# A change to a kernel

A Trainium2 kernel in raw Bass. Each change is traced through the code before it is run; then its result is given, and at the end why.

## The inputs

From the reference program:

~~~python
kernel_name = 'mk_seq_preln_d2_jaxref_r8_5ddeb3'
~~~

The reference program's inputs, by name, type and shape:

~~~text
L0_attn_hidden_states: float32 [2, 1024, 128]
L0_attn_q_w: float32 [128, 128]
L0_attn_k_w: float32 [128, 128]
L0_attn_v_w: float32 [128, 128]
L0_attn_b_w: float32 [128, 4]
L0_attn_qc_w: float32 [128, 1, 4]
L0_attn_kc_w: float32 [128, 1, 4]
L0_attn_vc_w: float32 [128, 1, 4]
L0_attn_fir_w1: float32 [128, 1, 1]
L0_attn_fir_w3: float32 [128, 1, 3]
L0_attn_fir_w7: float32 [128, 1, 7]
L0_attn_fir_w31: float32 [128, 1, 31]
L0_attn_mlp_w1: float32 [224, 128]
L0_attn_mlp_b1: float32 [128]
L0_attn_mlp_w2: float32 [128, 24]
L0_attn_mlp_b2: float32 [24]
L0_attn_gate_log_temp: float32 [4]
L0_attn_onorm_w: float32 [32]
L0_attn_o_w: float32 [128, 128]
L0_ffn_router_w: float32 [8, 128]
L0_ffn_router_b: float32 [8]
L0_ffn_gate_w: float32 [8, 512, 128]
L0_ffn_up_w: float32 [8, 512, 128]
L0_ffn_down_w: float32 [8, 128, 512]
L1_attn_Wq: float32 [128, 128]
L1_attn_bq: float32 [128]
L1_attn_Wk: float32 [128, 128]
L1_attn_bk: float32 [128]
L1_attn_Wv: float32 [128, 128]
L1_attn_bv: float32 [128]
L1_attn_Wo: float32 [128, 128]
L1_attn_bo: float32 [128]
L1_ffn_Wr: float32 [8, 128]
L1_ffn_W1: float32 [8, 128, 512]
L1_ffn_b1: float32 [8, 512]
L1_ffn_Wo: float32 [512, 128]
L1_ffn_bo: float32 [128]
L1_ffn_gamma: float32 [128]
L1_ffn_beta: float32 [128]
~~~

## The kernel

This version passes the check below. Parts that the changes do not touch are left out, as marked.

~~~python
import numpy as np
import concourse.bass as bass
import concourse.mybir as mybir
from concourse.alu_op_type import AluOpType as ALU
F32 = mybir.dt.float32
BF16 = mybir.dt.bfloat16
F16 = mybir.dt.float16
I32 = mybir.dt.int32
ACT = mybir.ActivationFunctionType
X = mybir.AxisListType.X
P = 128
B, L, D = 2, 1024, 128
T = B * L
NT = T // P
NTB = L // P
BLK = 512
NB = T // BLK
TPB = BLK // P
# ... lines 19 to 30 left out
        at = self.top
# ... lines 32 to 34 left out
    def cut(self, at, shape, dtype=F32):
# ... lines 36 to 45 left out
    def on(self, instruction, by=1):
# ... lines 47 to 49 left out
class Core:
    def __init__(self, nc):
        self.nc, self.mem, self.named = nc, {}, {}
        self.pe, self.dve, self.act, self.pool, self.sp = nc.tensor, nc.vector, nc.scalar, nc.gpsimd, nc.sync
        self.own_dve, self.own_act, self.own_pool = (Count(nc, "own_" + n) for n in ("dve", "act", "pool"))
        self.loads = Count(nc, "loads")
        self.psum = nc.alloc_psum_tensor("psum", [P, 8, BLK], F32)
# ... lines 57 to 71 left out
    def sb(self, name, shape, dtype=F32):
        self.mem[name] = self.arena.take(shape, dtype)
        return self.mem[name]
    def load(self, name, source, shape, dtype=F32):
        self.loads.on(self.sp.dma_start(self.sb(name, shape, dtype)[:], source), 16)
def dve_step(c, instruction):
    c.own_dve.on(instruction)
    c.dve.wait_ge(c.own_dve.sem, c.own_dve.n)
# ... lines 80 to 86 left out
def norm_roots(c, eps):
# ... lines 88 to 91 left out
    dve_step(c, dve.reciprocal(rs[:], rs[:]))
def norm_rows(c, x, n):
    mv, rs, xn = c.mem["mv"], c.mem["rs"], c.mem["xn"]
    for t in range(n * TPB, (n + 1) * TPB):
        c.dve.tensor_scalar(xn[:, t, :], x[:, t, :], mv[:, t, 0:1], rs[:, t:t + 1],
                            ALU.subtract, ALU.mult).then_inc(c.sem("n_row"), 1)
def norm_pe(c, banks, blocks=range(NB)):
    pe, ps, k, xn, ident = c.pe, c.psum, c.turn, c.mem["xn"], c.mem["ident"]
    for b in blocks:
# ... lines 101 to 103 left out
        for j in range(TPB):
            mm = pe.transpose(ps[:, banks[b % len(banks)], j * P:(j + 1) * P], xn[:, TPB * b + j, :], ident[:])
        mm.then_inc(c.sem("n_turned"), 1)
def norm_act(c, banks, out_at, blocks=range(NB)):
    act, ps, k, rs = c.act, c.psum, c.turn, c.mem["rs"]
# ... lines 109 to 125 left out
def logits_pe(c, name, weights, blocks=range(NB)):
    pe, ps, S = c.pe, c.psum, c.sem
    tokens = c.mem["xnT"][:, 0:T].rearrange("p (t q i) -> p t q i", q=4, i=32)
# ... lines 129 to 135 left out
def route_pe(c, name, top):
    pe, ps, s, S = c.pe, c.psum, c.mem, c.sem
# ... lines 138 to 144 left out
    for t in range(NT):
        mm = pe.matmul(counts[:, (t + 1) * NE:], s["ones"][:], chosen[:, t, :].unsqueeze(1).broadcast_to([P, NT - t, NE]),
# ... lines 147 to 158 left out
def route_dve(c, name, bias, top):
    s, dve, own, ps, S = c.mem, c.dve, c.own_dve, c.psum, c.sem
# ... lines 161 to 166 left out
    lo, eq, pick, l1, l2, best = (s[v] for v in ("lo", "eq", "pick", "l1", "l2", "best"))
# ... lines 168 to 171 left out
    if bias is not None:
        dve_step(c, dve.tensor_tensor(lo[:], wide[:, :, 0:NE], bias[:].unsqueeze(1).broadcast_to([P, NT, NE]), ALU.add))
    else:
        lo = wide[:, :, 0:NE]
    over_experts = lambda v: v[:].unsqueeze(2).broadcast_to([P, NT, NE])
    order = s["order"][:].unsqueeze(1).broadcast_to([P, NT, NE])
    def largest(of, value, mask):
        dve_step(c, dve.tensor_reduce(value[:], of, X, ALU.max))
        dve_step(c, dve.tensor_tensor(eq[:], of, over_experts(value), ALU.is_equal))
# ... lines 181 to 187 left out
    else:
        masks.append(second)
        dve_step(c, largest(lo[:], l1, first))
        dve_step(c, dve.scalar_tensor_tensor(pick[:], first, -3e38, lo[:], ALU.mult, ALU.add))
        dve_step(c, largest(pick[:], l2, second))
# ... lines 193 to 195 left out
    before, count = ps[:, 3, 0:NT * NE].rearrange("p (t e) -> p t e", e=NE), ps[:, 3, NT * NE:(NT + 1) * NE]
# ... lines 197 to 199 left out
    dve_step(c, dve.tensor_tensor(below[:], s["lower"][:].rearrange("p (a b) -> p a b", b=NE),
                                  tiles[:].unsqueeze(1).broadcast_to([P, NE, NE]), ALU.mult))
# ... lines 202 to 204 left out
    dve_step(c, dve.scalar_tensor_tensor(row[:], begin[:].unsqueeze(1).broadcast_to([P, NT, NE]), float(P), before, ALU.mult, ALU.add))
# ... lines 206 to 214 left out
    groups = [slice(q, q + step) for q in range(0, TC, step)]
    for r in groups:
        dve.tensor_tensor(at_tile[:, r, :], tile_of[:, r].unsqueeze(2).broadcast_to([P, step, n]),
                          tiles_at.unsqueeze(1).broadcast_to([P, step, n]), ALU.is_equal).then_inc(S(name + "_tile"), 1)
    for r in groups:
        dve.tensor_tensor(at_lane[:, r, :], lane_of[:, r].unsqueeze(2).broadcast_to([P, step, P]),
                          lanes.unsqueeze(1).broadcast_to([P, step, P]), ALU.is_equal).then_inc(S(name + "_lane"), 1)
    after, owner, expert = s["after"], s["owner"], s["expert"]
    dve.wait_ge(c.loads.sem, c.loads.n)
    dve_step(c, dve.tensor_tensor(after[:], s["index"][:].unsqueeze(2).broadcast_to([1, n, NE]),
                                  end[0:1, :].unsqueeze(1).broadcast_to([1, n, NE]), ALU.is_ge))
# ... lines 226 to 240 left out
def route_pool(c, name, top):
    s, pool, S = c.mem, c.pool, c.sem
    n, step, values = width_of(top), 2 * TPB, s["values"]
    pool.wait_ge(S(name + "_values"), 1)
    for q in range(0, top * NT, step):
        r = slice(q, q + step)
        pool.wait_ge(S(name + "_tile"), q // step + 1)
        pool.tensor_tensor(s["carry"][:, r, :], s["at_tile"][:, r, :], values[:, r].unsqueeze(2).broadcast_to([P, step, n]),
                           ALU.mult).then_inc(S(name + "_carry"), 1)
def gates_dve(c, name):
# ... lines 251 to 254 left out
    dve_step(c, dve.reciprocal(g[:, 0, :], g1[:]))
# ... lines 256 to 265 left out
def experts_pe(c, name, top, gated):
    pe, ps, m, S = c.pe, c.psum, c.mem, c.sem
# ... lines 268 to 275 left out
    def inner(a, half, bank, done):
        for f in range(FC):
            at = slice(half * F + f * P, half * F + (f + 1) * P)
            mm = pe.matmul(ps[:, bank, f * P:(f + 1) * P], w[:, a.pair, at], xt[:, a.pair, :], start=True, stop=True)
# ... lines 280 to 283 left out
    for s in range(n + 2):
# ... lines 285 to 297 left out
        if d.there:
            ed = bass.ds(expert_of(c, pe, d.t), 1) if gated else slice(0, 1)
# ... lines 300 to 307 left out
def experts_dve(c, name, top, gated, x=None):
    dve, ps, m, S = c.dve, c.psum, c.mem, c.sem
# ... lines 310 to 314 left out
    for s in range(n + 2):
# ... lines 316 to 328 left out
        if u.there and not gated:
            eb = expert_of(c, dve, u.t)
            dve.wait_ge(up, u.t + 1)
            dve.tensor_tensor(sg[:, u.pair, :].rearrange("p (f t) -> p f t", t=P), ps[:, u.pair, :].rearrange("p (f t) -> p f t", t=P),
                              merged(m["e_bias"][:, bass.ds(eb, 1), :]).unsqueeze(2).broadcast_to([P, FC, P]), ALU.add).then_inc(hidden, 1)
# ... lines 334 to 338 left out
        if not gated and s in BIAS_STEPS:
            at = slice(BIAS_STEPS[s] * TPB, (BIAS_STEPS[s] + 1) * TPB)
            for of, by in ((c.mem["xn"], m["f1_bo"]), (x, m["f1_beta"])):
                c.own_dve.on(dve.tensor_tensor(of[:, at, :], of[:, at, :], by[:].unsqueeze(1).broadcast_to([P, TPB, D]), ALU.add))
def experts_act(c, name, top, gated):
    act, ps, m, S = c.act, c.psum, c.mem, c.sem
# ... lines 345 to 366 left out
def experts_pool(c, name, top, src, dst):
    pool, m, S = c.pool, c.mem, c.sem
# ... lines 369 to 372 left out
    pool.wait_ge(S(name + "_rows"), c.rows)
# ... lines 374 to 394 left out
def results_sp(c, name, top, rows):
    for k in range(SLOTS):
        c.sp.wait_ge(c.sem(f"{name}_stored{k}"), 16 * len(range(k, tiles_of(top), SLOTS)))
    for n in range(NB):
        for k in reversed(range(top)):
            back = rows[k * T:(k + 1) * T].rearrange("(p t) d -> p t d", p=P)[:, n * TPB:(n + 1) * TPB, :]
            c.sp.dma_start(c.mem["e_back"][:, k, n * TPB:(n + 1) * TPB, :], back).then_inc(c.sem(f"{name}_back{n}{k}"), 16)
def tables_sp(c, w, name, top):
    n, at = width_of(top), TABLES_AT
# ... lines 404 to 419 left out
def sorted_memory(c, w, top, up):
# ... lines 421 to 423 left out
    for name, shape in (("lo", [P, NT, NE]), ("wide", [P, NT, 32]), ("eq", [P, NT, NE]), ("best", [P, NT]),
                        ("pick", [P, NT, NE]), ("l1", [P, NT]), ("l2", [P, NT]), ("g1", [P, NT]),
# ... lines 426 to 431 left out
        c.sb(name, shape)
    for name, shape in (("first", [P, NT + 1, NE]), ("second", [P, NT, NE]), ("sel", [P, NT + 1, NE]), ("ones", [P, P]),
                        ("earlier_b", [P, P])):
        c.sb(name, shape, BF16)
    for name, shape in (("at_lane", [P, top * NT, P]), ("at_tile", [P, top * NT, n]), ("carry", [P, top * NT, n]),
                        ("values", [P, top * NT])):
        c.sb(name, shape, F16)
    c.sb("more", [P, NE], I32)
    c.sb("tiles", [P, NE], I32)
    c.sb("source", [P, n], I32)
    c.sb("signed", [P, n], I32)
    c.sb("target", [P, n], I32)
    c.sb("whole", [P, 2, top, NT], I32)
    c.sb("expert", [1, n], I32)
# ... lines 446 to 448 left out
def ffn0_memory(c, w):
    sorted_memory(c, w, 2, 2 * F)
    c.sb("e_down", [P, NE, F])
def xnt_block(c):
    return lambda b: c.mem["xnT"][:, b * BLK:(b + 1) * BLK]
def rows_out_sp(c, name, k, blocks):
    at = slice(blocks[0] * TPB, (blocks[-1] + 1) * TPB)
    c.sp.dma_start(c.rows_x[k].rearrange("(p t) d -> p t d", p=P)[:, at, :], c.mem["xn"][:, at, :]).then_inc(c.sem(name + "_rows"), 16)
def ffn0_sp(c, w):
# ... lines 458 to 462 left out
    c.weights, c.rows = 32, 16 * NB
# ... lines 464 to 466 left out
def ffn0_dve(c, x):
    dve, own, S = c.dve, c.own_dve, c.sem
# ... lines 469 to 476 left out
    for n in range(NB):
        at = slice(n * TPB, (n + 1) * TPB)
# ... lines 479 to 509 left out
def ffn1_memory(c, w):
# ... lines 511 to 513 left out
    c.sb("e_down", [P, 1, F])
    c.sb("f1_off", [P, NT])
    c.sb("e_bias", [P, NE, FC])
# ... lines 517 to 526 left out
def ffn1_dve(c, x):
    m, dve, own, S = c.mem, c.dve, c.own_dve, c.sem
    bc = lambda v, k: m[v][:].unsqueeze(1).broadcast_to([P, k, D])
    last = slice(3 * TPB, NT)
# ... lines 531 to 533 left out
    dve_step(c, dve.reciprocal(m["rs"][:, last], m["rs"][:, last]))
# ... lines 535 to 537 left out
    y, bn, mv, rs, off, back = m["xn"], m["bn"], m["mv"], m["rs"], m["f1_off"], m["e_back"][:, 0]
    dve.wait_ge(S("f1_rows"), c.rows)
    experts_dve(c, "f1", 1, False, x)
    m["f1_biased"] = own.n
    def statistics(n):
# ... lines 543 to 549 left out
        at = slice(n * TPB, (n + 1) * TPB)
        dve.tensor_scalar(rs[:, at], mv[:, at, 1], 1e-12, None, ALU.add).then_inc(S("f1_var"), 1)
    def scales(n):
        at = slice(n * TPB, (n + 1) * TPB)
        dve.wait_ge(S("f1_root"), n + 1)
        dve_step(c, dve.reciprocal(rs[:, at], rs[:, at]))
        dve.scalar_tensor_tensor(off[:, at], mv[:, at, 0], -1.0, rs[:, at], ALU.mult, ALU.mult).then_inc(S("f1_off"), 1)
    def finish(n):
        at = slice(n * TPB, (n + 1) * TPB)
# ... lines 559 to 574 left out
def ffn1_act(c):
    m, act, S = c.mem, c.act, c.sem
    y, back, rs, off = m["xn"], m["e_back"][:, 0], m["rs"], m["f1_off"]
# ... lines 578 to 589 left out
    for n in range(NB):
        at = slice(n * TPB, (n + 1) * TPB)
# ... lines 592 to 596 left out
def ffn1_pool(c):
    pool, m, S = c.pool, c.mem, c.sem
    y, back = m["xn"], m["e_back"][:, 0]
    pool.wait_ge(c.own_dve.sem, m["f1_biased"])
    for n in range(NB):
        at = slice(n * TPB, (n + 1) * TPB)
        pool.wait_ge(S(f"f1_back{n}0"), 16)
        pool.tensor_tensor(y[:, at, :], y[:, at, :], back[:, at, :], ALU.add).then_inc(S("f1_summed"), 1)
    for n in range(2):
        at = slice(n * TPB, (n + 1) * TPB)
        pool.wait_ge(S("f1_scaled"), n + 1)
        pool.tensor_tensor(back[:, at, :], back[:, at, :], m["f1_gamma"][:].unsqueeze(1).broadcast_to([P, TPB, D]),
                           ALU.mult).then_inc(S("f1_gained"), 1)
def ffn1_pe(c):
# ... lines 611 to 613 left out
    for j in range(TPB):
        mm = c.pe.transpose(c.psum[:, 6, j * P:(j + 1) * P], c.mem["xn"][:, 3 * TPB + j, :], c.mem["ident"][:])
# ... lines 616 to 633 left out
NH, HD = 16, 8
NG = 4
HG = NH // NG
PAIRS = 7
KR = PAIRS * HD
KA = KR + 3
S1B = 64
QH = L // BLK
U = 2 * NTB
G = B * NG
TILES = 2 * U * G
QW, TE, UE = 256, 8, 4
QE = TILES // TE
AHEAD = 14
UNITS1 = ((1, 0), (1, 1), (0, 0), (0, 1), (1, 2), (1, 3), (0, 2), (0, 3))
DVE_UNITS = (1, 2)
NORM_BANKS = (3, 4, 5, 6)
# ... lines 651 to 657 stand in the diff
    for n in range(G * U * HG):
        out.append(("score", n))
        if n % HG == 1 and n // HG % UE == UE - 2 and n // HG + 2 < G * U:
            out.append(("rows", (n // HG + 2) // UE))
    return out
TAKEN = {item: i for i, item in enumerate(evictions())}
FIVE = TAKEN["score", LAST_MAXIMA * HG]
# ... lines 665 to 668 left out
def attn1_memory(c, w):
    c.sb("a1_part", [P, 4, 3, BLK], BF16)
    c.sb("a1_v", [P, NT, D])
    c.sb("a1_q", [P, NG, L // QW, HG, QW], BF16)
    c.sb("a1_p", [P, 3 * HG, BLK])
    c.sb("a1_o", [P, B * NG * QH, BLK])
    c.mem["a1_t"] = c.mem["a1_o"][:, 8:16, :].rearrange("p (n k) t -> p n k t", k=2)
    c.sb("a1_mx", [P, 4, TE])
# ... lines 677 to 682 stand in the diff
        c.mem[name] = c.arena.cut(at, shape, dtype)
        at += words_of(shape, dtype)
    two = float(np.frombuffer(np.array([0x3F803F80], np.uint32).tobytes(), np.float32)[0])
    pool_step(c, pool.memset(c.mem["a1_k"][32:64].rearrange("p g h t -> p (g h t)").bitcast(F32), two))
    pool_step(c, pool.memset(c.mem["a1_va"][:], 0.0))
    pool_step(c, pool.memset(c.mem["a1_va"][:, :, :, HD:2 * HD], 1.0))
    pool_step(c, pool.tensor_copy(c.mem["a1_id"][:], c.mem["ident"][:]))
def attn1_loads(c, w):
    at = TABLES_AT - 3140
# ... lines 692 to 702 left out
def tiles_before(u):
    return [n for n in (2 * u + AHEAD, 2 * u + AHEAD + 1) if n < TILES]
def attn1_pe(c):
    pe, ps, m, S = c.pe, c.psum, c.mem, c.sem
    xnT, q, kk, va, pt, o = m["xnT"], m["a1_q"], m["a1_k"], m["a1_va"], m["a1_p"], m["a1_o"]
    norm_pe(c, NORM_BANKS, (0, 1))
    pe.wait_ge(c.ahead.sem, c.ahead.n)
    def project(n):
# ... lines 711 to 716 left out
        xs = xnT[:, b * BLK:(b + 1) * BLK]
# ... lines 718 to 721 left out
    def project_v(b):
        pe.wait_ge(S("n_xnt"), NB * c.turn + b + 1)
        for j in range(TPB):
            mm = pe.matmul(ps[:, 3 + b, j * D:(j + 1) * D], xnT[:, (b * TPB + j) * P:(b * TPB + j + 1) * P],
                           m["a1_wv"][:], start=True, stop=True)
        mm.then_inc(S("a1_vp"), 1)
    def max_half(n, half):
        g, qq, h, qt = tile_at(n)
        k, bank = g % NG, 3 + 2 * (n % 2)
        if half == 0:
# ... lines 732 to 740 left out
            if n >= 2:
                pe.wait_ge(S("a1_red"), n - 1)
        rows = slice(S1B, S1B + KR)
        mm = pe.matmul(ps[:, bank + half, :], q[rows, k, qq, h, qt * P:(qt + 1) * P],
                       kk[rows, k, h, half * BLK:(half + 1) * BLK], start=True, stop=True)
        if half == 1:
            mm.then_inc(S("a1_s1"), 1)
    def free_bank(i):
        if before_in_bank(i) is not None:
            pe.wait_ge(S("a1_exp"), before_in_bank(i) + 1)
        elif i >= FIVE:
            pe.wait_ge(S("a1_red"), TILES)
    def turn_rows(e):
        i = TAKEN["rows", e]
# ... lines 755 to 761 left out
    def scores(u, j):
        st, e, kb = u // U, u // UE, 2 * (u % UE) + j // 2
        k, i = st % NG, TAKEN["score", u * HG + j]
        if j == 0 and u % U == 0:
# ... lines 766 to 769 left out
        for x in range(2):
            h = 2 * (j % 2) + x
            mm = pe.matmul(ps[:, bank_of(i), x * QW:(x + 1) * QW], kk[0:KA, k, h, kb * P:(kb + 1) * P],
                           q[0:KA, k, e % 4, h, :], start=True, stop=True)
        mm.then_inc(S("a1_s2"), 1)
    def values(u, i):
        st, e, kb = u // U, u // UE, 2 * (u % UE) + i
        if kb == 0:
            pe.wait_ge(S("a1_va"), st + 1)
            if e:
                pe.wait_ge(S("a1_o"), e)
        pe.wait_ge(S("a1_exp"), TAKEN["score", u * HG + 2 * i + 1] + 1)
        for h in range(HG):
            mm = pe.matmul(ps[32 * h:32 * h + 32, 7, 0:QW], va[:, kb, (st % NG) * HG + h, :],
                           pt[:, (u % 3) * HG + 2 * i + h // 2, h % 2 * QW:(h % 2 + 1) * QW],
                           start=kb == 0, stop=kb == NTB - 1, skip_group_check=True)
        if i == 1:
# ... lines 787 to 807 stand in the diff
    project(0)
    project(1)
    project(2)
    norm_pe(c, NORM_BANKS, (2, 3))
    project_v(0)
    project_v(1)
    project(3)
# ... lines 815 to 823 left out
    for u in range(G * U):
        beside = tiles_before(u)
        for i, n in enumerate(beside or (None, None)):
            for half in range(2):
                if n is not None:
                    max_half(n, half)
                scores(u, 2 * i + half)
            if u >= 2:
# ... lines 832 to 839 stand in the diff
    values(G * U - 1, 0)
    values(G * U - 1, 1)
    project_out(3, (0,))
    pick(QE - 1)
    project_out(3, (1,))
    for b in range(3):
        pe.wait_ge(S("n_row"), NT * (c.turn + 1) + TPB)
        if b:
            pe.wait_ge(S("a1_nrow"), TPB * b)
        for j in range(TPB):
            mm = pe.transpose(ps[:, b, j * P:(j + 1) * P], c.mem["xn"][:, b * TPB + j, :], m["ident"][:])
        mm.then_inc(S("n_turned"), 1)
def attn1_dve(c, x):
    dve, own, ps, m, S = c.dve, c.own_dve, c.psum, c.mem, c.sem
    mx, part = m["a1_mx"], m["a1_part"]
# ... lines 855 to 869 left out
    def subtract(n, third):
        t, p2 = m["a1_t"][:, n], part[:, n]
# ... lines 872 to 876 left out
    def max_tile(n):
        bank, e = 3 + 2 * (n % 2), n // TE
# ... lines 879 to 881 left out
        dve.tensor_reduce(mx[:, e % 4, n % TE:n % TE + 1],
                          ps[:, bank:bank + 2, :].rearrange("p a b -> p (a b)"), X, ALU.max).then_inc(S("a1_red"), 1)
    project(0)
    project(1)
    project(2)
    subtract(1, 1)
    subtract(2, 1)
    subtract(1, 2)
    subtract(2, 2)
    project(3)
    for n in range(TILES):
# ... lines 893 to 936 stand in the diff
    pt, o = m["a1_p"], m["a1_o"]
    norm_act(c, NORM_BANKS, xnt_block(c), (0, 1))
    act.wait_ge(c.ahead.sem, c.ahead.n)
    def leading(n):
        if n >= 4:
            act.wait_ge(S(f"a1_st{n - 4}"), 48)
            if n - 4 < FIRST:
# ... lines 944 to 952 left out
    def biased(n):
# ... lines 954 to 959 left out
        for k, bank in enumerate(BANKS[n]):
            z = act.activation(m["a1_t"][:, n % 4, k, :], ps[:, bank, :], ACT.Identity,
# ... lines 962 to 985 left out
    def rows(e):
        i = TAKEN["rows", e]
# ... lines 988 to 991 left out
    def output(e):
        act.wait_ge(S("a1_pv"), (e + 1) * UE)
        act.copy(o[:, e // 2, e % 2 * QW:(e % 2 + 1) * QW], ps[:, 7, 0:QW]).then_inc(S("a1_o"), 1)
    rows(0)
    for u in range(G * U):
        for h in range(HG):
            i = TAKEN["score", u * HG + h]
# ... lines 999 to 1001 left out
            act.activation(pt[:, (u % 3) * HG + h, :], ps[:, bank_of(i), :], ACT.Exp, scale=float(HD) ** -0.5).then_inc(S("a1_exp"), 1)
            if h == 1 and u % UE == UE - 2 and u + 2 < G * U:
                rows((u + 2) // UE)
        if u in (0, 8, 16):
            leading(5 + u // 8)
        if u in (2, 11, 19):
            following(5 + u // 8)
        if u > 1 and u % UE == 1:
            output(u // UE - 1)
    output(QE - 1)
    table_ahead(c)
# ... lines 1013 to 1019 stand in the diff
                       bias=m["a1_off"][:, t - TPB:t - TPB + 1]).then_inc(S("a1_nrow"), 1)
    for b in range(3):
        act.wait_ge(S("n_turned"), NB * (c.turn + 1) + b + 1)
        act.copy(xnt_block(c)(b), ps[:, b, :]).then_inc(S("n_xnt"), 1)
def pool_step(c, instruction):
    c.own_pool.on(instruction)
    c.pool.wait_ge(c.own_pool.sem, c.own_pool.n)
def attn1_pool(c, x):
    pool, own, m, S = c.pool, c.own_pool, c.mem, c.sem
    va, v, mx, mn, msp = m["a1_va"], m["a1_v"], m["a1_mx"], m["a1_mn"], m["a1_ms"]
    pool.wait_ge(c.ahead.sem, c.ahead.n)
    def subtract(n):
        k = 0 if n == 0 else n - 2
        t, part = m["a1_t"][:, n % 4], m["a1_part"][:, n % 4]
        pool.wait_ge(S("a1_h0"), n + 1)
        pool.tensor_tensor(t[:, 1, :], t[:, 0, :], part[:, 0, :], ALU.subtract).then_inc(S("a1_r1"), 1)
        pool.wait_ge(S("a1_r1"), k + 1)
        pool.wait_ge(S("a1_h1"), n + 1)
        pool.tensor_tensor(part[:, 2, :], t[:, 1, :], part[:, 1, :], ALU.subtract).then_inc(S("a1_r2"), 1)
        pool.wait_ge(S("a1_r2"), k + 1)
    def rotate(n):
# ... lines 1041 to 1043 left out
        pool_step(c, pool.tensor_tensor(t[:, 0, :], t[:, 0, :], m["a1_cos"][:, lpos:lpos + BLK], ALU.mult))
        pool_step(c, pool.tensor_tensor(t[:, 1, :], t[:, 1, :], m["a1_sin"][:, lpos:lpos + BLK], ALU.mult))
        pool.tensor_tensor(t[:, 0, :], t[:, 0, :], t[:, 1, :], ALU.add).then_inc(S("a1_r0"), 1)
        pool.wait_ge(S("a1_r0"), n + 1)
    def values(st):
        k, b = st % NG, st // NG
        if st >= NG:
            pool.wait_ge(S("a1_pv"), (st - NG + 1) * U)
        at = slice(k * HG * HD, (k + 1) * HG * HD)
        pool.tensor_tensor(va[:, :, k * HG:(k + 1) * HG, 0:HD],
                           v[:, b * NTB:(b + 1) * NTB, at].rearrange("p t (h d) -> p t h d", d=HD),
# ... lines 1055 to 1060 stand in the diff
        pool.wait_ge(S("a1_mn"), e + 1)
        if e:
            pool.wait_ge(S("a1_s2"), TAKEN["rows", e - 1] + 1)
        pool_step(c, pool.tensor_copy(msp[:, 0, :], mn[:, 0]))
        pool_step(c, pool.tensor_tensor(mn[:, 1], mn[:, 0], msp[:, 0, :], ALU.subtract))
# ... lines 1066 to 1071 stand in the diff
    subtract(4)
    pool.wait_ge(S("a1_v"), NB)
    values(0)
    split_rows(0)
    for st in range(1, NG):
        values(st)
    rotate(5)
# ... lines 1079 to 1085 left out
    rotate(7)
    split_rows(5)
    subtract(7)
    split_rows(6)
    pool.tensor_tensor(x[:], x[:], m["a1_bo"][:].unsqueeze(1).broadcast_to([P, NT, D]), ALU.add).then_inc(S("a1_biased"), 1)
    pool.wait_ge(S("a1_biased"), 1)
    for e in range(7, QE):
# ... lines 1093 to 1103 stand in the diff
            sp.wait_ge(S(("a1_h0", "a1_h1")[third]), n + 1)
        elif n in DVE_UNITS:
            sp.wait_ge(S("a1_r2d"), n)
        else:
            sp.wait_ge(S("a1_r2"), 1 if n == 0 else n - 1)
        at = slice(heads[0] * HD, heads[1] * HD)
        to = scr[what].rearrange("h d r t -> (h d) r t")[at, :, b * BLK:(b + 1) * BLK]
        rows = to[:, 3 * third:min(3 * third + 3, PAIRS), :] if what == 0 else to[:, third:PAIRS:3, :]
        part = m["a1_part"][at, n % 4, third, :].unsqueeze(1).broadcast_to([rows.shape[0], rows.shape[1], BLK])
        sp.dma_start(rows, part).then_inc(S(f"{sem}{n}"), 16)
    def store_all(n):
        for third in range(3):
            store(n, third, (0, NH), "a1_st")
    def load(what, base, k, at, to, sem):
        sp.dma_start(to, scr[what][k * HG:(k + 1) * HG, :, :, at].rearrange("h d r t -> (d r) h t")).then_inc(S(sem), 16)
    def load_q(base, k, b, qq, name):
        at = slice(b * L + qq * QW, b * L + (qq + 1) * QW)
        load(0, base, k, at, q[base:base + KR, k, qq], name)
    def group(base, g, name):
        k, b = g % NG, g // NG
        load(1, base, k, slice(b * L, (b + 1) * L), kk[base:base + KR, k], name)
        for qq in range(L // QW):
            load_q(base, k, b, qq, name)
# ... lines 1127 to 1141 stand in the diff
        for third in range(3):
            store(n, third, first, "a1_sf")
            if n == 0 and third < 2:
                store(n, third, others, "a1_st")
    for n in range(FIRST):
        sp.wait_ge(S(f"a1_sf{n}"), 48)
        what, b = UNITS1[n]
        if what == 0:
            load_q(S1B, 0, 0, 0, "a1_first")
            load_q(S1B, 0, 0, 1, "a1_q1")
        else:
            load(1, S1B, 0, block[b], kk[S1B:S1B + KR, 0, :, block[b]], "a1_first")
    store(0, 2, others, "a1_st")
    for n in range(1, FIRST):
        for third in range(3):
            store(n, third, others, "a1_st")
    store_all(3)
    sp.wait_ge(S("a1_st3"), 48)
    load_q(S1B, 0, 0, 2, "a1_q2")
    load_q(S1B, 0, 0, 3, "a1_q3")
# ... lines 1162 to 1189 stand in the diff
        if e % 4 == 3 and e // 4 + 3 < G:
            g = e // 4 + 3
            sp.wait_ge(S("a1_s1"), 32 * (g - NG + 1))
# ... lines 1193 to 1199 stand in the diff
    attn1_sp(c)
    attn1_pe(c)
    attn1_act(c, x)
    attn1_dve(c, x)
    attn1_pool(c, x)
    tables_sp(c, w, "f1", 1)
    c.sp.wait_ge(c.sem("n_row"), NT * (c.turn + 1) + TPB)
    c.sp.wait_ge(c.sem("a1_nrow"), 2 * TPB)
    rows_out_sp(c, "f1", 1, range(3))
def attn1_layout(a, out):
# ... lines 1210 to 1215 left out
    pick = np.zeros((HG, 32, 2, HG, HD), np.float32)
    for h in range(HG):
        for d in range(HD):
            pick[h, d, 0, h, d] = pick[h, HD, 1, h, d] = 1
    out["a1_sel"] = pick.reshape(P, 64)
# ... lines 1221 to 1224 left out
    inv = (f(1.0) / f(10000.0) ** (np.arange(0, HD, 2, dtype=f) / f(HD))).astype(f)
    ang = np.repeat(np.arange(L, dtype=f)[:, None] * inv[None, :], 2, axis=1).T
    sign = np.where(np.arange(HD) % 2 == 0, f(-1), f(1))[:, None]
# ... lines 1228 to 1237 left out
W_, SUO = (0, 5), ((1, 2), (3, 4))
ORD = (0, 2, 1, 3)
# ... lines 1240 to 1248 left out
BS, BU, BO = (slice(k * CH, (k + 1) * CH) for k in range(3))
FIRS = ((1, 0, 1), (2, 1, 2), (3, 3, 8))
UNITS = ((), (5, 1), (2, 0))
HEADS = [slice(32 * h, 32 * h + 32) for h in range(H0)]
# ... lines 1253 to 1261 left out
def attn0_memory(c, w, x_in):
    sp, x, S = c.sp, c.mem["x"], c.sem
    def first(name, source, shape):
        sp.dma_start(c.sb(name, shape)[:], source).then_inc(S("a0_l_" + name), 16)
    def rows(n):
        sp.dma_start(x[:, n * TPB:(n + 1) * TPB, :], block_of(x_in, n)).then_inc(S(f"x{n}"), 16)
    rows(0)
    rows(1)
    first("a0_w3", w["a0_w3"], [D, 3, D])
    sp.dma_start(c.mem["ident"][:], w["ident"]).then_inc(S("ident"), 16)
    c.mem["ab"] = c.sb("a0_ab", [P, 2, BLK])
    c.mem["a0_taps"] = c.mem["ab"][:, 0, :].rearrange("p (j d) -> p j d", j=4)
    sp.dma_start(c.mem["ab"][:, 0, :], w["a0_taps"].partition_broadcast(P)).then_inc(S("a0_l_a0_taps"), 16)
    rows(2)
    rows(3)
# ... lines 1277 to 1284 left out
    c.sb("a0_wfir", [P, 44, 32])
    c.sb("a0_eps", [P, 2])
    c.sb("a0_tt", [P, 3, H0])
    c.sb("a0_lo", [P, NT, 24])
    c.sb("a0_m", [P, NT * H0])
    c.sb("a0_zero", [P, P])
    c.sb("a0_one", [P, 1])
    c.sb("a0_warm", [P, 9])
# ... lines 1293 to 1315 left out
    at = 5 * T - B * HALF * HALF
    m["a0_turned"] = brf[:, at:at + B * HALF * HALF].rearrange("p (b i k) -> p b i k", b=B, i=HALF)
    m["part"] = a.take([P, NB, BLK])
    m["csum"] = m["part"].rearrange("p (k s) t -> p k s t", k=2)
    m["sq"] = a.take([P, 2, BLK])
    m["xp"] = m["xnT"][:, 0:B * (L + 3)].rearrange("p (b t) -> p b t", b=B)
    m["xnd"] = m["xn"][:].rearrange("p t d -> p (t d)")
    m["prod"] = m["xnd"][:, 0:4 * HALF * HALF].rearrange("p (u i j) -> p u i j", u=4, i=HALF)
    m["rr"] = m["part"][:, 2:4, :]
# ... lines 1325 to 1347 left out
def block_sl(n):
    return slice(n * BLK, (n + 1) * BLK)
def attn0_sp(c):
    sp, m, S = c.sp, c.mem, c.sem
# ... lines 1352 to 1362 left out
def attn0_pool(c):
    pool, m, S = c.pool, c.mem, c.sem
# ... lines 1365 to 1367 left out
    pool_step(c, pool.memset(ttf, 0.0))
# ... lines 1369 to 1384 left out
    pool_step(c, pool.tensor_copy(m["spread"][0:72], ex))
    pool_step(c, pool.tensor_copy(m["ident_b"][:], m["ident"][:]))
    pool_step(c, pool.tensor_tensor(rest, ex[:, 0, :], m["fw1row"][0:72], ALU.mult))
    pool_step(c, pool.tensor_copy(parts[:, 0, :], rest))
    pool_step(c, pool.tensor_tensor(rest, rest, parts[:, 0, :], ALU.subtract))
    pool_step(c, pool.tensor_copy(parts[:, 1, :], rest))
    pool.tensor_tensor(parts[:, 2, :], rest, parts[:, 1, :], ALU.subtract).then_inc(S("a0_tables"), 1)
    pool.wait_ge(S("a0_tables"), 1)
    for j in (0, 1):
        n = ORD[j]
        pool.wait_ge(S("a0_hc"), j + 1)
        pool.tensor_tensor(stt[:, n, :], stt[:, n, :], m["part"][:, n, :], ALU.add).then_inc(S("a0_hfull"), 1)
    for j in (0, 1):
# ... lines 1398 to 1400 left out
        pool_step(c, pool.tensor_tensor(stt[96:128, n, :], stt[96:128, n, :], m["sqb"][96:128, j, :], ALU.subtract))
        pool.tensor_scalar(stt[96:128, n, :], stt[96:128, n, :], 0.0, None, ALU.max).then_inc(S("a0_hst"), 1)
        pool.wait_ge(S("a0_hst"), j + 1)
    for j in (0, 1):
        t, to = tmp[:, j], fu[:, block_sl(ORD[j])]
        for u in range(1, NU):
            pool.wait_ge(S("a0_mul"), j * NU + u + 1)
            add = pool.tensor_tensor(to, to, t[:, u - 1, :], ALU.add)
            if u < NU - 1:
                pool_step(c, add)
# ... lines 1411 to 1420 left out
def attn0_dve(c, x):
    dve, own, ps, m, S = c.dve, c.own_dve, c.psum, c.mem, c.sem
# ... lines 1423 to 1431 left out
    def variances(n):
# ... lines 1433 to 1435 left out
        at = slice(n * TPB, (n + 1) * TPB)
        dve.tensor_scalar(rs[:, at], mv[:, at, 1], 1e-5, None, ALU.add).then_inc(S("n_var" if n == NB - 1 else "a0_var"), 1)
    def rows(n):
        at = slice(n * TPB, (n + 1) * TPB)
# ... lines 1440 to 1443 left out
        dve_step(c, dve.reciprocal(rs[:, at], rs[:, at]))
# ... lines 1445 to 1447 left out
    rows(0)
    dve.wait_ge(S("a0_l_a0_w3"), 16)
    dve.wait_ge(S("a0_l_a0_taps"), 16)
    dve.tensor_tensor(m["a0_wf"], m["a0_w3"][:, 0, :].unsqueeze(1).broadcast_to([D, 4, D]),
                      m["a0_taps"], ALU.mult).then_inc(S("a0_wf"), 1)
    variances(2)
    rows(1)
    variances(3)
    rows(2)
    rows(3)
# ... lines 1458 to 1472 left out
    dve.tensor_tensor(m["a0_wfir"][:], m["a0_fw"][:].unsqueeze(2).broadcast_to([P, 44, 32]),
                      m["a0_diag"][:].unsqueeze(1).broadcast_to([P, 44, 32]), ALU.mult).then_inc(S("a0_wfir"), 1)
# ... lines 1475 to 1482 left out
    dve.tensor_copy(sbuf[:, :, :, EYE, :].rearrange("p k b i -> p (k b) i"),
                    m["a0_diag"][:].unsqueeze(1).broadcast_to([P, 2 * B, CH])).then_inc(S("a0_begun"), 1)
# ... lines 1485 to 1508 left out
    for n in range(B * GR):
# ... lines 1510 to 1512 left out
        own.on(dve.tensor_tensor(am[:, b, :, 4 * g:4 * g + 4].rearrange("p i n -> p n i"), prods[:, :, 1, :],
                                 m["a0_strict"][:].unsqueeze(1).broadcast_to([P, 4, CH]), ALU.mult))
        dve.tensor_tensor(op[:, 4 * g:4 * g + 4, b, AT, :], prods[:, :, 0, :],
                          m["a0_incl"][:].unsqueeze(1).broadcast_to([P, 4, CH]), ALU.mult).then_inc(S("a0_am"), 1)
# ... lines 1517 to 1525 left out
    for i in range(1, HALF):
        dve_step(c, dve.tensor_tensor(prod[:, :, 0:i, 0:i], asub_d[:, :, i, 0:i].unsqueeze(2).broadcast_to([P, 4, i, i]),
# ... lines 1528 to 1531 left out
    def multiplied(k, shape, first, second):
        rows, columns, depth = shape
        terms = places[k % 3][:, 0:rows * columns * depth].rearrange("p (i j k) -> p i j k", i=rows, j=columns)
        own.on(dve.tensor_tensor(terms, first.broadcast_to([P, rows, columns, depth]), second.broadcast_to([P, rows, columns, depth]), ALU.mult))
        return terms
    def lower(k):
        b, at = k % 2, k // 2 * QUART
# ... lines 1539 to 1541 left out
        b, at = k % 2, k // 2 * QUART
        return multiplied(k, (HALF, QUART, at + QUART), zt[:, b, :, 0:at + QUART].unsqueeze(2),
                          turned[:, b, at:at + QUART, 0:at + QUART].unsqueeze(1))
    def product(terms_of, out_of):
        terms, made, sums = terms_of(0), own.n, []
        for k in range(8):
            if k < 7:
                if k >= 2:
                    dve.wait_ge(own.sem, sums[k - 2])
                following, later = terms_of(k + 1), own.n
            dve.wait_ge(own.sem, made)
            sums.append(own.on(dve.tensor_reduce(out_of(k % 2, slice(k // 2 * QUART, k // 2 * QUART + QUART)), terms, X, ALU.add)))
# ... lines 1554 to 1566 left out
    for n in range(NCH):
        bank = SUO[n % 2]
        for b in range(B):
            dve.wait_ge(S("a0_u"), n * B + b + 1)
            dve.transpose(uh[:, b, :], ps[:, bank[b], BU]).then_inc(S("a0_uh"), 1)
        for b in range(B):
            dve.wait_ge(S("a0_s"), n * B + b + 1)
            if n < NCH - 1:
                dve.transpose(st[:, b, :], ps[:, bank[b], BS]).then_inc(S("a0_sc"), 1)
        for b in range(B):
            dve.tensor_copy(delta[:, b, n, :], ps[:, bank[b], BO]).then_inc(S("a0_oc"), 1)
# ... lines 1578 to 1583 left out
        if n == 6:
            dve.wait_ge(S("a0_temperature"), 2)
            dve.reciprocal(g2, g1).then_inc(S("a0_temperature"), 1)
    stt, sqb, fu, part, tmp, lo, mh = (m[n] for n in ("stt", "sqb", "fu", "part", "tmp", "a0_lo", "a0_m"))
    def logits(e):
        at = slice(8 * e, 8 * e + 8)
# ... lines 1590 to 1594 left out
        dve_step(c, dve.tensor_tensor(lh, ps[:, LOGIT, e * 192:e * 192 + 192].rearrange("p (t k) -> p t k", k=24),
                                      m["a0_b2"][:].unsqueeze(1).broadcast_to([P, 8, 24]), ALU.add))
        dve.wait_ge(S("a0_temperature"), 3)
        dve_step(c, dve.tensor_tensor(lo4, lo4, g2.unsqueeze(1).unsqueeze(3).broadcast_to([P, 8, H0, S6]), ALU.mult))
        dve_step(c, dve.tensor_reduce(mx, lo6, X, ALU.max))
        dve.tensor_tensor(lo6, lo6, mx.unsqueeze(2).broadcast_to([P, 32, S6]), ALU.subtract).then_inc(S("a0_lm"), 1)
    def weights(e):
# ... lines 1602 to 1605 left out
        dve_step(c, dve.reciprocal(mx, mx))
        dve_step(c, dve.tensor_tensor(lo6, lo6, mx.unsqueeze(2).broadcast_to([P, 32, S6]), ALU.mult))
        at = slice(8 * e, 8 * e + 8)
# ... lines 1609 to 1615 left out
    for j in (2, 3):
        n = ORD[j]
        dve.wait_ge(S("a0_stat"), 20 + j + 1)
        dve.tensor_tensor(stt[:, n, :], ps[:, SUMS[n], :], part[:, n, :], ALU.add).then_inc(S("a0_full"), 1)
# ... lines 1620 to 1627 left out
        at = block_sl(ORD[j])
# ... lines 1629 to 1631 left out
    def add_out(j):
        n = ORD[j]
        dve.wait_ge(S("a0_out"), j + 1)
        xb = x[:, n * TPB:(n + 1) * TPB, :]
        dve_step(c, dve.tensor_tensor(xb, xb, ps[:, OUT[j], :].rearrange("p (t d) -> p t d", d=D), ALU.add))
        norm_stats(c, x, n)
    for j in range(NB):
        sl, t = block_sl(ORD[j]), tmp[:, j]
        for u, s in enumerate(BRANCH):
# ... lines 1641 to 1648 left out
            to = fu[:, sl] if u == 0 else t[:, u - 1, :]
            dve.tensor_tensor(to, br[:, s, sl], ps[:, WB[k % 3], :], ALU.mult).then_inc(S("a0_mul"), 1)
# ... lines 1651 to 1668 left out
def attn0_act(c):
    act, own, ps, m, S = c.act, c.own_act, c.psum, c.mem, c.sem
    xp, z2, csum, raw, bt, br, sq, ab, rs, rr = (m[n] for n in ("xp", "z2", "csum", "raw", "bt", "br", "sq", "ab", "rs", "rr"))
    def root(n):
        act.wait_ge(S("n_var" if n == NB - 1 else "a0_var"), 1 if n == NB - 1 else n + 1)
        at = slice(n * TPB, (n + 1) * TPB)
# ... lines 1675 to 1677 left out
        at = n % 2 * BLK
# ... lines 1679 to 1694 left out
    def projected(n):
        for s, bank in enumerate(CONV[n % 2][1:]):
            act.wait_ge(S("a0_kv"), 2 * n + s + 1)
            act.copy(z2[:, s, n // 2, 3 + n % 2 * BLK:3 + n % 2 * BLK + BLK], ps[:, bank, :]).then_inc(S("a0_z2"), 1)
# ... lines 1699 to 1734 left out
    def all_sums(n):
        act.wait_ge(S("a0_stat"), 5 * n + 5)
        act.copy(m["part"][:, n, :], ps[:, STAT[n % 2], :]).then_inc(S("a0_part"), 1)
# ... lines 1738 to 1770 left out
        at = br[:, 4, n * BLK + begin:n * BLK + end]
# ... lines 1772 to 1890 left out
def attn0_pe(c):
    pe, ps, m, S = c.pe, c.psum, c.mem, c.sem
    xp, br, sq, ab, v4, op = (m[n] for n in ("xp", "br", "sq", "ab", "v4", "op"))
    rr = m["rr"]
    def turned_rows(n):
# ... lines 1896 to 1898 left out
        for j in range(TPB):
            mm = pe.transpose(ps[:, SSUM[n % 2], j * P:(j + 1) * P], m["xn"][:, TPB * n + j, :], m["ident"][:])
# ... lines 1901 to 1909 left out
    def projected(n):
# ... lines 1911 to 1915 left out
        for s, bank in enumerate(CONV[n % 2][1:]):
            pe.matmul(ps[:, bank, :], m["a0_w3"][:, s + 1, :], xp[:, n // 2, 3 + n % 2 * BLK:3 + n % 2 * BLK + BLK],
# ... lines 1918 to 1940 left out
        b, at = u // 4, 32 * (u % 4)
# ... lines 1942 to 2029 left out
        at = xp[:, n // 2, 3 + n % 2 * BLK + begin:3 + n % 2 * BLK + end]
# ... lines 2031 to 2069 left out
    for n in range(NCH):
        bank = SUO[n % 2]
# ... lines 2072 to 2106 left out
    def expanded(k):
        j, u = k // NU, k % NU
        rows = m["turned"][0:72, j, :]
# ... lines 2110 to 2115 left out
        mm = pe.matmul(ps[:, WB[k % 3], :], m["spread"][0:72, BRANCH[u], :], rows, start=True, stop=u > 0, skip_group_check=True)
# ... lines 2117 to 2210 left out
        for part in range(3):
# ... lines 2212 to 2281 left out
    c.rows = 32
# ... lines 2283 to 2296 left out
~~~

## The check

Each version is built for the chip and then run in the instruction-level simulator with its race detector on. The run must end, and the outputs must be finite and agree with the reference within bounds. A version can fail by a data race, a semaphore race, a deadlock, NaN or inf, wrong values, a read of memory that it has not written, or a refusal by the build. The simulator fills memory that was never written with NaN and refuses most reads of bytes that still belong to an earlier tile.

## Change 1, to the kernel above

~~~diff
--- before.py
+++ after.py
@@ -651,7 +651,6 @@
 FIRST = 3
 LATER = (4, 6, 5, 7)
 BANKS = ((0, 1), (2, 7), (0, 1), (2, 7), (0, 1), (5, 6), (3, 4), (2, 7))
-OUT_UNITS = {G * U - 6: 0, G * U - 5: 1, G * U - 3: 2}
 LAST_MAXIMA = (TILES - AHEAD + 1) // 2 + 1
 def evictions():
     out = [("rows", 0)]
@@ -677,6 +676,8 @@
     c.sb("a1_mn", [P, 2, TE])
     c.sb("a1_mt", [P, P], BF16)
     c.sb("a1_off", [P, 2 * TPB])
+    c.sb("a1_r", [P, 2, QW])
+    c.sb("a1_less", [P, 1])
 def attn1_ahead(c):
     pool, at = c.pool, AHEAD_AT
     for name, shape, dtype in (("a1_k", [P, NG, HG, L], BF16), ("a1_va", [P, NTB, NH, 32], F32), ("a1_ms", [P, 3, TE], BF16), ("a1_id", [P, P], BF16)):
@@ -787,21 +788,28 @@
             mm.then_inc(S("a1_pv"), 1)
     def pick(e):
         pe.wait_ge(S("a1_o"), e + 1)
-        if e == QE - 2:
-            pe.wait_ge(S("a1_added"), 3)
+        if e == QE - 3:
+            pe.wait_ge(S("a1_last"), 1)
+        elif e > QE - 3:
+            pe.wait_ge(S("a1_added"), e - QE + 4)
         else:
-            pe.wait_ge(S("a1_back"), 7)
+            pe.wait_ge(S("a1_red"), TILES)
         part = o[:, e // 2, e % 2 * QW:(e % 2 + 1) * QW]
         for k in range(2):
-            mm = pe.matmul(ps[96:128, 3, k * QW:(k + 1) * QW], m["a1_sel"][:, k * 32:(k + 1) * 32], part, start=True, stop=True)
+            mm = pe.matmul(ps[96:128, 4 if e == QE - 2 else 3, k * QW:(k + 1) * QW], m["a1_sel"][:, k * 32:(k + 1) * 32], part,
+                           start=True, stop=True)
         mm.then_inc(S("a1_pick"), 1)
     def project_out(b, halves=range(2)):
-        if b >= 2:
-            pe.wait_ge(S("a1_added"), b - 1)
+        if b == 0:
+            pe.wait_ge(S("a1_red"), TILES)
+        if b == 1:
+            pe.wait_ge(S("a1_added"), 1)
         for n in halves:
-            pe.wait_ge(S("a1_back"), 2 * b + n + 1)
+            pe.wait_ge(S("a1_div"), 2 * b + n + 1)
+            if b >= 2:
+                pe.wait_ge(S("a1_last"), 2 if b == 2 else 3 + n)
             for j in (2 * n, 2 * n + 1):
-                mm = pe.matmul(ps[:, 3 + b % 2, j * D:(j + 1) * D], xnT[:, (b * TPB + j) * P:(b * TPB + j + 1) * P],
+                mm = pe.matmul(ps[:, 4 - b // 2 if b < 3 else 4, j * D:(j + 1) * D], xnT[:, (b * TPB + j) * P:(b * TPB + j + 1) * P],
                                m["a1_wo"][:], start=True, stop=True)
         if halves[-1] == 1:
             mm.then_inc(S("a1_out"), 1)
@@ -832,8 +840,15 @@
                 values(u - 2, i)
             if i == 0 and u % UE == UE - 2 and u + 2 < G * U:
                 turn_rows((u + 2) // UE)
-        if u in OUT_UNITS:
-            project_out(OUT_UNITS[u])
+        if u == G * U - 7:
+            project_out(0)
+            pick(QE - 4)
+        if u == G * U - 6:
+            project_out(1)
+        if u == G * U - 5:
+            pick(QE - 3)
+        if u == G * U - 3:
+            project_out(2)
     values(G * U - 2, 0)
     values(G * U - 2, 1)
     pick(QE - 2)
@@ -893,44 +908,34 @@
         max_tile(n)
     dense, sums = m["xnT"], m["xn"][:].rearrange("p t d -> p (t d)")
     def divide(n):
-        at = slice(n * QW, (n + 1) * QW)
-        of = slice(0, P if n < 6 else 96)
-        dve.wait_ge(S(f"a1_dense{n}"), (NG if n < 6 else NG - 1) * 2 * HG * 16)
-        dve_step(c, dve.reciprocal(sums[of, at], sums[of, at]))
-        z = dve.tensor_tensor(dense[of, at], dense[of, at], sums[of, at], ALU.mult)
-        if n < 6:
-            z.then_inc(S("a1_back"), 1)
-    def divide_last(n):
-        at, of = slice(n * QW, (n + 1) * QW), slice(96, P)
-        dve.wait_ge(S("a1_pick"), n - 5)
-        dve_step(c, dve.reciprocal(sums[of, at], ps[of, 3, QW:2 * QW]))
-        dve.tensor_tensor(dense[of, at], ps[of, 3, 0:QW], sums[of, at], ALU.mult).then_inc(S("a1_back"), 1)
+        k = n - 4
+        bank, at, of = 4 if n == 6 else 3, slice(n * QW, (n + 1) * QW), slice(96, P)
+        dve.wait_ge(S("a1_pick"), k + 1)
+        dve_step(c, dve.reciprocal(sums[of, at], ps[of, bank, QW:2 * QW]))
+        dve.tensor_tensor(dense[of, at], ps[of, bank, 0:QW], sums[of, at], ALU.mult).then_inc(S("a1_last"), 1)
     def add_out(b):
         dve.wait_ge(S("a1_out"), b + 1)
         xb = x[:, b * TPB:(b + 1) * TPB, :]
-        dve.tensor_tensor(xb, xb, ps[:, 3 + b % 2, :].rearrange("p (t d) -> p t d", d=D), ALU.add).then_inc(S("a1_added"), 1)
+        bank = (4, 4, 3, 4)[b]
+        dve.tensor_tensor(xb, xb, ps[:, bank, :].rearrange("p (t d) -> p t d", d=D), ALU.add).then_inc(S("a1_added"), 1)
         dve.wait_ge(S("a1_added"), b + 1)
         norm_stats(c, x, b)
     dve.wait_ge(S("a1_biased"), 1)
-    for n in range(4):
-        divide(n)
     add_out(0)
+    divide(4)
     add_out(1)
-    divide(4)
     divide(5)
     add_out(2)
     mv, rs, most = c.mem["mv"], c.mem["rs"], slice(0, 3 * TPB)
     dve.wait_ge(own.sem, own.n)
     dve.tensor_scalar(rs[:, most], mv[:, most, 1], 1e-5, None, ALU.add).then_inc(S("a1_nvar"), 1)
     divide(6)
-    divide(7)
     dve.wait_ge(S("a1_nroot"), 1)
     dve_step(c, dve.reciprocal(rs[:, most], rs[:, most]))
     at = slice(TPB, 3 * TPB)
     dve.scalar_tensor_tensor(m["a1_off"][:], mv[:, at, 0], -1.0, rs[:, at], ALU.mult, ALU.mult).then_inc(S("a1_noff"), 1)
-    divide_last(6)
+    divide(7)
     norm_rows(c, x, 0)
-    divide_last(7)
     add_out(3)
 def attn1_act(c, x):
     act, ps, m, S = c.act, c.psum, c.mem, c.sem
@@ -1013,7 +1018,6 @@
     rs, xn, most = c.mem["rs"], c.mem["xn"], slice(0, 3 * TPB)
     act.wait_ge(S("a1_nvar"), 1)
     act.activation(rs[:, most], rs[:, most], ACT.Sqrt).then_inc(S("a1_nroot"), 1)
-    act.wait_ge(S("a1_back"), 6)
     act.wait_ge(S("a1_noff"), 1)
     for t in range(TPB, 3 * TPB):
         act.activation(xn[:, t, :], x[:, t, :], ACT.Identity, scale=rs[:, t:t + 1],
@@ -1055,6 +1059,17 @@
                            m["a1_bv"][:, at].rearrange("p (h d) -> p h d", d=HD).unsqueeze(1).broadcast_to([P, NTB, HG, HD]),
                            ALU.add).then_inc(S("a1_va"), 1)
         pool.wait_ge(S("a1_va"), st + 1)
+    dense, sums = m["xnT"], m["xn"][:].rearrange("p t d -> p (t d)")
+    def divide(n, rows):
+        at = slice(n * QW, (n + 1) * QW)
+        pool.wait_ge(S(f"a1_dense{n}"), 2 * 16 * (NG if rows == P else NG - 1))
+        d, r, t = sums[0:rows, at], m["a1_r"][0:rows, 0], m["a1_r"][0:rows, 1]
+        pool_step(c, pool.tensor_tensor(r, d, m["a1_less"][0:rows, :].broadcast_to([rows, QW]), ALU.pow))
+        pool_step(c, pool.tensor_tensor(t, d, r, ALU.mult))
+        pool_step(c, pool.tensor_scalar(t, t, -1.0, 2.0, ALU.mult, ALU.add))
+        pool_step(c, pool.tensor_tensor(r, r, t, ALU.mult))
+        pool.tensor_tensor(dense[0:rows, at], dense[0:rows, at], r, ALU.mult).then_inc(S("a1_div"), 1)
+        pool.wait_ge(S("a1_div"), n + 1)
     def split_rows(e):
         pool.wait_ge(S("a1_red"), TE * (e + 1))
         pool.tensor_scalar(mn[:, 0], mx[:, e % 4, :], -1.0, None, ALU.mult).then_inc(S("a1_mn"), 1)
@@ -1066,6 +1081,7 @@
         pool_step(c, pool.tensor_copy(msp[:, 1, :], mn[:, 1]))
         pool.tensor_tensor(msp[:, 2, :], mn[:, 1], msp[:, 1, :], ALU.subtract).then_inc(S("a1_split"), 1)
         pool.wait_ge(S("a1_split"), e + 1)
+    pool_step(c, pool.memset(m["a1_less"][:], -1.0))
     subtract(0)
     subtract(3)
     rotate(4)
@@ -1093,11 +1109,18 @@
         split_rows(e)
         if e >= 12 and e % 4 == 0 and e // 4 + 1 < G:
             values(e // 4 + 1)
+        if 18 <= e < 22:
+            divide(e - 18, P)
+        if e in (QE - 3, QE - 2):
+            divide(e - QE + 7, 96)
+    divide(6, 96)
+    divide(7, 96)
 def attn1_sp(c):
     nc, sp, m, S = c.nc, c.sp, c.mem, c.sem
     q, kk, mt, o = m["a1_q"], m["a1_k"], m["a1_mt"], m["a1_o"]
     dense, sums = m["xnT"], m["xn"][:].rearrange("p t d -> p (t d)")
     scr = [nc.dram_tensor(f"scr_{n}", [NH, HD, PAIRS, T], BF16, kind="Internal").ap() for n in "qk"]
+    outs = nc.dram_tensor("scr_o", [QE, P, QW], F32, kind="Internal").ap()
     def store(n, third, heads, sem):
         what, b = UNITS1[n]
         if third < 2:
@@ -1127,15 +1150,16 @@
     def max_rows(e):
         sp.wait_ge(S("a1_exp"), TAKEN["rows", e] + 1)
         sp.dma_start(q[KR:KA, e // 4 % NG, e % 4].rearrange("i h t -> i (h t)"), mt[0:3 * TE, :]).then_inc(S(f"a1_mrow{e % 2}"), 16)
+    def put_by(e):
+        sp.wait_ge(S("a1_o"), e + 1)
+        sp.dma_start(outs[e], o[:, e // 2, e % 2 * QW:(e % 2 + 1) * QW]).then_inc(S(f"a1_by{e % 2}"), 16)
     def collect(e):
         g, n = e // 4 % NG, e // 16 * 4 + e % 4
-        at = slice(n * QW, (n + 1) * QW)
-        part = o[:, e // 2, e % 2 * QW:(e % 2 + 1) * QW]
-        sp.wait_ge(S("a1_o"), e + 1)
-        for h in range(HG):
-            to = slice((g * HG + h) * HD, (g * HG + h + 1) * HD)
-            sp.dma_start(dense[to, at], part[32 * h:32 * h + HD, :]).then_inc(S(f"a1_dense{n}"), 16)
-            sp.dma_start(sums[to, at], part[32 * h + HD:32 * h + 2 * HD, :]).then_inc(S(f"a1_dense{n}"), 16)
+        to, at = slice(g * HG * HD, (g + 1) * HG * HD), slice(n * QW, (n + 1) * QW)
+        part = outs[e].rearrange("(h r) t -> h r t", r=32)
+        sp.wait_ge(S(f"a1_by{e % 2}"), 16 * (e // 2 + 1))
+        sp.dma_start(dense[to, at], part[:, 0:HD, :]).then_inc(S(f"a1_dense{n}"), 16)
+        sp.dma_start(sums[to, at], part[:, HD:2 * HD, :]).then_inc(S(f"a1_dense{n}"), 16)
     block = [slice(b * BLK, (b + 1) * BLK) for b in range(QH)]
     first, others = (0, HG), (HG, NH)
     for n in range(FIRST):
@@ -1162,28 +1186,35 @@
     for n in range(FIRST):
         sp.wait_ge(S(f"a1_st{n}"), 48)
     group(0, 0, "a1_two0")
+    max_rows(0)
     group(S1B, 1, "a1_one1")
     store_all(4)
-    max_rows(0)
+    max_rows(1)
     group(0, 1, "a1_two1")
-    max_rows(1)
-    group(S1B, 2, "a1_one2")
     max_rows(2)
     store_all(5)
+    group(S1B, 2, "a1_one2")
+    max_rows(3)
+    put_by(0)
     group(0, 2, "a1_two2")
-    max_rows(3)
+    max_rows(4)
+    put_by(1)
+    collect(0)
+    store_all(6)
+    max_rows(5)
+    put_by(2)
+    collect(1)
     group(S1B, 3, "a1_one3")
-    max_rows(4)
-    store_all(6)
+    max_rows(6)
+    put_by(3)
+    collect(2)
     group(0, 3, "a1_two3")
-    for e in (5, 6):
-        max_rows(e)
-    for e in range(4):
-        collect(e)
     store_all(7)
     for e in range(7, QE):
-        collect(e - 3)
         max_rows(e)
+        if e - 3 < QE - 4:
+            put_by(e - 3)
+        collect(e - 4)
         if e == 7:
             for n in range(4, 8):
                 sp.wait_ge(S(f"a1_st{n}"), 48)
@@ -1193,7 +1224,6 @@
             group(S1B, g, f"a1_one{g}")
             sp.wait_ge(S("a1_pv"), U * (g - NG + 1))
             group(0, g, f"a1_two{g}")
-    collect(QE - 3)
     for qh in range(2):
         sp.wait_ge(S(f"a1_mrow{qh}"), 16 * QE // 2)
 def attn1(c, w, x):
~~~

### Trace

1. Hunks, in order.
   - `OUT_UNITS` goes.
   - `a1_r` [P,2,256] F32 and `a1_less` [P,1] arrive in SBUF.
   - PE: `pick` and `project_out` get new waits (`a1_last`, `a1_div`, `a1_red`, `a1_added`) and banks 3/4. Their call sites become u = 121, 122, 123 and 125.
   - DVE: `divide` keeps only rows 96:128 of columns n = 4..7. `add_out` banks are (4,4,3,4).
   - ACT: the wait `a1_back` 6 goes.
   - Pool: a reciprocal by `pow` plus a Newton step, `divide`, and a memset of `a1_less`.
   - SP: `put_by` to DRAM `scr_o`, `collect` as two DMAs, and a reordered early sequence. The tail `collect(QE - 3)` goes.

2. Constants: G*U = 128, TILES = 256, QE = 32, UE = 4, NG = 4, LAST_MAXIMA = 122.

3. Is each part put by and collected exactly once? `put_by` runs 0..3, then e-3 for e = 7..30, giving 4..27. `collect` runs 0, 1, 2, then e-4 for e = 7..31, giving 3..27. Each is put before it is collected. Parts 28..31 go through `pick`.
   - For n = 0, e = 0, 4, 8, 12 gives 4*2*16 = 128, which equals `2 * 16 * NG`.
   - For n = 4, e = 16, 20, 24 gives 96, which equals `2 * 16 * (NG - 1)`.

4. Can two puts in flight meet one wait on `a1_by{e%2}`? The order is put 0, put 1, collect 0, put 2, collect 1, put 3, collect 2, put 4, collect 3, put 5, collect 4. Put e+2 always follows collect e, whose wait is `16 * (e // 2 + 1)`. The Trainium skill's DMA page warns about two DMAs sharing a semaphore; here put e has been waited to its full count before put e+2 is issued. The same wait orders the DRAM read after the DRAM write.

5. Shapes. `part[:, 0:HD, :]` is [4,8,256] and `dense[to, at]` is [32,256]: 8192 elements each, in order (h d), t. `max_rows` already copies `mt[0:3 * TE, :]` [24,128] into a [3,1024] view, so equal counts with different shapes can be accepted. On the SBUF side the partition is dim 0. All 128 rows of `o` hold data, because each value matmul writes 32 rows and `a1_va` is zeroed first.

6. Does an earlier `collect(0)` overwrite `xnT` while projections read it? `put_by(0)` waits for `a1_o` 1, hence for values up to u = 3. The printed projections precede the u loop on PE. Those for units 4..7 are in left-out lines. BANKS puts unit 7 in bank 7, which the value sums occupy from the pass u = 2. The printed lines give no sign of a late reader.

7. SP order against deadlock. `max_rows(e)` needs ACT at u = 4e-2 and feeds scores at u = 4e. New waits ahead of it, among them:
   - `put_by(0)` (ACT u = 5) after `max_rows(3)` (u = 10).
   - `put_by(1)` (u = 9) after `max_rows(4)`.
   - `put_by(3)` (u = 17) after `max_rows(6)` (u = 22).

   All are met earlier than what precedes them. `store_all(5)` and `store_all(6)` stay between the same `max_rows`. Group one1 comes after `max_rows(0)` and is needed at u = 9. Group two1 comes after `max_rows(1)` and is needed at u = 16. Group one2 is needed at u = 25. No cycle.

8. Pool inside the loop: could `divide` hold up `split_rows`? `divide(0)` follows split 18 and needs `collect(12)`, in SP's trip 16 (`max_rows(16)`, u = 62). Split 19 is used at u = 74. `divide(3)` after split 21 needs `collect(15)` in trip 19 (u = 74); split 22 is used at u = 86. `divide(4)` after split 29 needs `collect(24)` in trip 28 (u = 110); split 30 is used at u = 118. `divide(5)` needs `collect(25)`, trip 29 (u = 114); split 31 is used at u = 122. All run forward.

9. Bank 4. `project_out(0)` waits for `a1_red` 256; the last maxima were issued at u = 120, so u = 121 can wait. `project_out(1)` waits for `a1_added` 1. `pick(30)` waits for 30-32+4 = 2, after `add_out(1)`. `project_out(3,(0,))` waits for `a1_last` 3, after `divide(6)` read bank 4. `add_out(3)` reads it last.

10. Bank 3. `pick(28)` waits for `a1_red` 256, and `a1_o` 29 comes from ACT u = 117. `pick(29)` waits for `a1_last` 1. `project_out(2)` waits for `a1_last` 2. `pick(31)` waits for `a1_added` 3. DVE's `bank = 4 if n == 6 else 3` matches PE. Score banks after FIVE are left out, but the previous version already placed output products in 3 and 4 from u = 122 on.

11. Tail cycle? DVE runs add 0, div 4, add 1, div 5, add 2, div 6, div 7, add 3. PE runs out 0, pick 28, out 1, pick 29, out 2, pick 30, half of out 3, pick 31, the other half. Each DVE wait on a PE item is for one whose own waits on DVE are for earlier DVE items. `a1_div` 7 and 8 come from Pool after its loop and need only collects up to 27.

12. Is the removed `a1_back` wait on ACT still covered? ACT writes `xn` tokens 4..11, columns 512..1535, which are sums n = 2..5. `a1_noff` follows `add_out(2)`, which needs `a1_out` 3; PE had then waited for `a1_div` 6 and `a1_last` 2. That covers Pool's and DVE's reads. `norm_rows(x, 0)` on columns 0..511 is covered by `a1_div` 2 through `a1_out` 1.

13. The removed `collect(QE - 3)` carried `a1_o` 30 (ACT u = 121). `max_rows(31)` waits on a rows eviction issued on ACT at u = 122, which is later, so `tables_sp` loses nothing.

14. Pool arithmetic. All operands are F32, and in SBUF as GPSIMD requires. r = d^-1, then r(2-dr); d is a sum of exponentials, so positive. Each step goes through `pool_step`, and `a1_r` is reused only after `pool.wait_ge(S("a1_div"), n + 1)`. Whether Pool accepts `pow` in a two-tensor form the Trainium skill does not say. `a1_less` is written on Pool, with a wait, before use.

15. Placement: growth is 2048 + 4 bytes, and the arena total cannot be formed. In the printed lines, what stands ahead of the memset of `a1_less` in `attn1_pool` is the wait on `c.ahead`. Whether its bytes were a buffer of the previous layer still being read depends on left-out layout lines. `a1_r` is first written in `divide(0)`, behind its wait on `a1_dense0`, and is safe.

16. Weighing: counts, banks and order all close. The riskiest new access is PE's reuse of bank 4 by `project_out(3)` after `pick(30)`, closed by `pe.wait_ge(S("a1_last"), 2 if b == 2 else 3 + n)`. What remains is the legality of `pow` on Pool and the unseen placement of `a1_less`; neither is shown to fail. The forecast is a pass.

Verdict before the run: it passes the check (chance of passing: 70 in 100).

### Result

The version passed the check. It also gave the right result on a Trainium2 chip.

## Why change 1 passed

A near version failed with a data race:

~~~text
PsumBankConflict: PSUM bank conflict (core 0): PE WRITE(psum) and the earlier DVE READ(psum) both use PSUM bank 3, partitions 96-127, and nothing orders them: the earlier instruction is DVE instruction #1081 and engine PE is only synchronized with DVE instructions through #1070.
Prior Instruction I-14657 : DVE TensorTensor wait:S[own_dve]>=277 out=[dt.float32@xnT_set+198656:[[2056, 32], [1, 256]]] in=[dt.float32@psum_set+394752:[[4096, 32], [1, 256]], dt.float32@xn_set+197888:[[2048, 32], [1, 256]]] op=AluOpType.mult  update:S[a1_last]++1
[cut]
~~~

From that version to this one:

~~~diff
--- before.py
+++ after.py
@@ -808,5 +808,5 @@
             pe.wait_ge(S("a1_div"), 2 * b + n + 1)
             if b >= 2:
-                pe.wait_ge(S("a1_last"), 2 * b + n - 3)
+                pe.wait_ge(S("a1_last"), 2 if b == 2 else 3 + n)
             for j in (2 * n, 2 * n + 1):
                 mm = pe.matmul(ps[:, 4 - b // 2 if b < 3 else 4, j * D:(j + 1) * D], xnT[:, (b * TPB + j) * P:(b * TPB + j + 1) * P],
~~~

The tightest place is bank 3. It passes from `pick(QE - 3)` to `divide(5)`, which reads partitions 96 to 127, and then to `project_out(2)`, whose matmuls write all 128 partitions (`4 - b // 2` is 3 for b = 2). What keeps this safe is `pe.wait_ge(S("a1_last"), 2 if b == 2 else 3 + n)`: two increments mean `divide(4)` and `divide(5)` have both finished.

The near version waited for `2 * b + n - 3`. That differs at one point only: b = 2, n = 0 gives 1 instead of 2. Dense tile 4 is ready by then, but nothing says that `divide(5)` has finished reading bank 3.

The message names that reader. `psum_set+394752` is 96*4096 + 3*512, and `xn_set+197888` is 96*2048 + 5*256, so it is the multiply of `divide(5)`, updating `a1_last`. The PE write is given no id; it is likely the first matmul of `project_out(2)`, since only the wait ahead of that first half changed.

The deciding rule is in the message and in the Trainium skill's PSUM page: TensorE and VectorE must not touch one bank and 32-partition quadrant unordered. Here the columns overlap as well: the two matmuls of that half write columns 0 to 255, which are the ones read. The near version on a chip: not run.

The trace in hindsight. Step 10 decided it: "`project_out(2)` waits for `a1_last` 2", the very value the near version lacked. Step 16 named the b = 3 arm on bank 4 as riskiest, while the near version's conflict came from the b = 2 arm of the same line, on bank 3; the trace had closed both. The build and the chip run settle step 14's doubt: GPSIMD takes the two-tensor `pow`. Step 15's placement of `a1_less` raised no fault in the run, but its layout lines are unprinted. Step 6 and the score banks in step 10 also rested on left-out lines.

To carry over. When a matmul's wait counts finished evictions, check the count against the last reader of the destination PSUM bank as well as against the readiness of the input tile. Do so for each half that first writes the bank.
